# A change to a kernel

A Trainium2 kernel in raw Bass. Each change is traced through the code before it is run; then its result is given, and at the end why.

## The inputs

The reference program's inputs, by name, type and shape:

~~~text
x: float32 [64, 64, 1024]
itok_B_3_7: int32 [64]
itok_B_4_50: int32 [64]
L0_cond_A: float32 [8, 1024, 16]
L0_cond_B: float32 [8, 16, 1024]
L0_ffn_W_base: float32 [1024, 1024]
L0_ffn_b_base: float32 [1024]
L0_ffn_lora_A: float32 [16, 8, 1024]
L0_ffn_lora_B: float32 [16, 1024, 8]
L0_ffn_router_W: float32 [16, 1024]
L0_ffn_router_b: float32 [16]
L0_ffn_domain_prior: float32 [16]
L0_ffn_active: int32 [4]
L1_cond_A: float32 [64, 1024, 16]
L1_cond_B: float32 [64, 16, 1024]
L1_ffn_W: float32 [1024, 1024]
L1_ffn_b: float32 [1024]
L1_ffn_A: float32 [4, 8, 1024]
L1_ffn_Bm: float32 [4, 1024, 8]
L1_ffn_Wr: float32 [4, 1024]
~~~

## The kernel

This version passes the check below. Parts that the changes do not touch are left out, as marked.

~~~python
from contextlib import ExitStack
import concourse.bass as bass
from concourse import mybir
F32 = mybir.dt.float32
F32R = mybir.dt.float32r
BF16 = mybir.dt.bfloat16
I32 = mybir.dt.int32
ALU = mybir.AluOpType
ACT = mybir.ActivationFunctionType
AX = mybir.AxisListType
P = 128
D = 1024
KT = D // P
SEQS = 64
LEN = 64
RANK = 16
GROUP = 8
STEPS = SEQS // GROUP
TOK = GROUP * LEN
HALF = TOK // 2
HSEQ = GROUP // 2
HR_ = HSEQ * RANK
ADAPT0 = 8
EXP = 4
ER = 8
LR = EXP * ER
FC = EXP * (ER + 1)
HC = P + LR + 2
CH = 4
KC = KT // CH
TT = TOK // P
# ... lines 32 to 34 left out
WIDE = D + FC
WIDE_PARTS = ((slice(0, 384), 0), (slice(768, WIDE), 1), (slice(384, 768), 2))
F_PART = 1
F_AT = D - 768
QUARTERS = (2, 3, 0, 1)
EPS = 1e-12
L1ROWS = (slice(0, HR_), slice(HR_, P))
L0ROWS = (slice(HR_, P), slice(0, HR_))
E0ROWS = (slice(HR_, HR_ + LR), slice(0, LR))
E1ROWS = (slice(HR_ + LR, P), slice(LR, 2 * LR))
def two_layer_adapter_lora(nc, x_in, id0_row, all_ids, a0, b0_tab, ab1_tab, w0, w1, exp0, exp0_rows,
                           exp1_in, exp1_rows, bias, identity, marks, out):
    with ExitStack() as ctx:
        def sb(name, shape, dt=F32):
            return ctx.enter_context(nc.sbuf_tensor(name, shape, dt))
        def split(name, shape):
            return sb(name + "_hi", shape, F32R), sb(name + "_lo", shape, F32R)
        def sem(name):
# ... lines 53 to 75 stand in the diff
        sel = sb("sel", [P, 2, P], F32R)
        hsb = sb("hsb", [P, 2, P])
        hb = hsb[:, 1, LR:LR + 1]
        hts = tuple(t[:, 0:P] for t in c0s)
        hls = split("hls", [P, 2, P])
        f0s = sb("f0s", [P, 2, FC], F32R)
        f1s = sb("f1s", [P, 2, 2, FC], F32R)
        lp = sb("lp", [P, TT * P + HR_])
        lg = sb("lg", [P, TT, EXP])
        mx = sb("mx", [P, TT])
        ex = sb("ex", [P, TT, EXP])
        rs = sb("rs", [P, 2, TT])
        ident = sb("ident", [P, P])
        mark = sb("mark", [P, HALF + P], BF16)
        mask = mark[:, 0:HALF].rearrange("p (a t) -> p a t", a=1).to_broadcast([P, 2, HALF])
        adapter_of = mark[:, HALF:]
        idi = sb("idi", [P, 2, STEPS], I32)
        idf = sb("idf", [P, 2, STEPS])
        ids = sb("ids", [1, 2 * SEQS + EXP], I32)
        cb = sb("cb", [P, 2, EXP])
        bia = sb("bia", [P, 2, KT])
        bsum = sb("bsum", [P, KT])
# ... lines 98 to 115 stand in the diff
            sem(n) for n in ("ids_in", "ident_in", "marks_in", "exp0_in", "exp1_in", "rows_in", "a0_in"))
        w0_in = [sem(f"w0_in{i}") for i in range(KT)]
        w1_in = [sem(f"w1_in{i}") for i in range(KT)]
        x_in_sem = [sem(f"x_in{i}") for i in range(CH)]
        x0_in = [sem(f"x0_in{i}") for i in range(CH)]
# ... lines 121 to 132 stand in the diff
        b_hi, b_lo, a_hi, a_lo = (sem(n) for n in ("b_hi", "b_lo", "a_hi", "a_lo"))
        cm_done, c0_hi, c0_lo, sel_built, sel_done = (
            sem(n) for n in ("cm_done", "c0_hi", "c0_lo", "sel_built", "sel_done"))
        k1_hi, k1_lo, h_done, h_sum, h_copied, ht_done, ht_hi, ht_lo = (
            sem(n) for n in ("k1_hi", "k1_lo", "h_done", "h_sum", "h_copied", "ht_done", "ht_hi", "ht_lo"))
        m1_done, m1_hi, m1_lo, f1_lo = (sem(n) for n in ("m1_done", "m1_hi", "m1_lo", "f1_lo"))
        z_done, sm_step, exp_done, alpha_done, l_done, t_done, l_hi, l_lo = (
            sem(n) for n in ("z_done", "sm_step", "exp_done", "alpha_done", "l_done", "t_done", "l_hi", "l_lo"))
        z_sum, q_done, qm_done, c1_done, c1_hi, c1_lo = (
            sem(n) for n in ("z_sum", "q_done", "qm_done", "c1_done", "c1_hi", "c1_lo"))
        d_done, d_out = sem("d_done"), sem("d_out")
# ... lines 144 to 157 left out
        a_raw = abraw[:, :, 1, :].rearrange("p b (k r) -> p b k r", k=KT)
        def result_banks(last):
            return ps_d + [ps_p, ps_h] if last else ps_d
        def after_step(eng, signal, count):
            if not (isinstance(count, int) and count == 0):
                eng.wait_ge(signal, count)
        @block.sync
        def _(sp):
            def load_x(g, par, i):
                sp.dma_start(xraw[par][:, KC * i:KC * (i + 1), :],
                             x_in[bass.ds(g, 1), :, KC * i:KC * (i + 1), :]
                             .rearrange("a p k t -> p (a k) t")).then_inc(x_in_sem[i], 16)
            def values(first, count, limit):
                return nc.values_load_multi_w_load_instructions(
                    ids[0:1, bass.ds(first, count)], (mybir.EngineType.SP,), min_val=0, max_val=limit - 1)[1]
            def pick(g):
                return tuple(zip(values(g * GROUP, GROUP, ADAPT0), values(g * GROUP + SEQS, GROUP, SEQS)))
            def gather(picks, seqs):
                for b in seqs:
                    n0, n1 = picks[b]
                    sp.dma_start(b0raw[:, b, :],
                                 b0_tab[bass.ds(n0, 1)].rearrange("a p n -> p (a n)")).then_inc(gathered, 16)
                    sp.dma_start(abraw[:, b, :, :].rearrange("p a n -> p (a n)"),
# ... lines 181 to 212 stand in the diff
            def body(g, par, last):
                ahead = not (isinstance(g, int) and g >= STEPS - 2)
                if ahead:
                    picks = pick(g + 2)
                    sp.wait_ge(a_lo, g + 2)
                    gather(picks, range(GROUP))
                for i in range(CH):
                    sp.wait_ge(d_out, KT * g + KC * (i + 1))
                    sp.dma_start(out[bass.ds(g, 1), :, KC * i:KC * (i + 1), :]
                                 .rearrange("a p k t -> p (a k) t"),
                                 xraw[par][:, KC * i:KC * (i + 1), :]).then_inc(stored[i], 16)
                    if ahead and i > 0:
                        sp.wait_ge(stored[i - 1], 16 * g + 16)
                        load_x(g + 2, par, i - 1)
                if ahead:
                    sp.wait_ge(stored[CH - 1], 16 * g + 16)
                    load_x(g + 2, par, CH - 1)
            steps(sp, body, 3)
            for i in range(CH):
                sp.wait_ge(stored[i], 16 * STEPS)
        @block.tensor
        def _(pe):
            def product(acc, left, right, first=True, final=True):
                (lh, ll), (rh, rl) = left, right
                pe.matmul(acc, lh, rh, start=first, stop=False, skip_group_check=True)
                pe.matmul(acc, lh, rl, start=False, stop=False, skip_group_check=True)
                return pe.matmul(acc, ll, rh, start=False, stop=final, skip_group_check=True)
            def stacked(acc, high, low, right, first=True, final=True):
                n = right.shape[-1]
                pe.matmul(acc, high, right.rearrange("p a n -> p (a n)"), start=first, stop=False,
                          skip_group_check=True)
                return pe.matmul(acc[:, 0:n], low, right[:, 0, :], start=False, stop=final,
                                 skip_group_check=True)
            def part(pair, *index):
                return tuple(t[index] for t in pair)
            ALL = slice(None)
            def wide_product(n, adapters, weights, k):
                cols, at = WIDE_PARTS[n]
# ... lines 251 to 304 stand in the diff
                    high, low = (t[:, k, 1:3, :].rearrange("p a n -> p (a n)") for t in bst)
# ... lines 306 to 327 stand in the diff
                def route(layer, coefs, weights):
                    for j in range(TT):
                        if layer == 1 and j % 2 == 0:
                            pe.wait_ge(c1_lo, 2 * g + j // 2 + 1)
                        high, low = part(coefs, ALL, slice(j * P, (j + 1) * P))
                        mm = stacked(ps_z[:, j * 2 * FC:(j + 1) * 2 * FC], high, low,
                                     weights[:, j // 2, :, :] if layer else weights[:])
                    mm.then_inc(z_done, 1)
                def turn():
                    for j in range(TT):
                        at = j * P + (j // 2) * HR_
# ... lines 339 to 355 stand in the diff
                turn()
                wide(2, range(KT // 2, KT))
                product(ps_s[:], part(hts, ALL, ALL), part(k1, ALL, ALL), True, False)
                pe.wait_ge(l_lo, 4 * g + 2)
                for half in range(2):
                    cols = slice(half * HALF, (half + 1) * HALF)
                    mm = product(ps_s[:, cols], part(hls, ALL, half, ALL), part(k2, ALL, cols), False, True)
                mm.then_inc(q_done, 1)
                banks = result_banks(last)
                def from_layer0(m):
                    product(banks[m % len(banks)][:], part(m0s, ALL, slice(m * P, (m + 1) * P)), part(k1, ALL, ALL),
# ... lines 367 to 387 left out
                for m in range(KT):
                    if m >= len(banks):
                        pe.wait_ge(d_out, KT * g + (m + 1 - len(banks)))
                        from_layer0(m)
                    for half in range(2):
                        cols = slice(half * HALF, (half + 1) * HALF)
                        mm = product(banks[m % len(banks)][:, cols], part(m1x, ALL, half, slice(m * P, (m + 1) * P)),
                                     part(k2, ALL, cols), False, True)
                    mm.then_inc(d_done, 1)
            steps(pe, body)
        @block.scalar
        def _(act):
            def copy(dst, src):
                return act.activation(dst, src, ACT.Copy)
# ... lines 402 to 413 stand in the diff
                act.wait_ge(gathered, 16 * 2 * GROUP * (g + 1))
                for q in QUARTERS:
                    copy(b_quarter(bst[0], q), b_raw(q)).then_inc(b_hi, 1)
            def split_a(g):
                act.wait_ge(gathered, 16 * 2 * GROUP * (g + 1))
                copy(a1s[0][:].rearrange("p k (b r) -> p b k r", b=GROUP), a_raw).then_inc(a_hi, 1)
            def h_and_k1(g):
                act.wait_ge(h_sum, 2 * g + 2)
                copy(hsb[:, 1, HR_:HR_ + LR], hsb[:, 1, 0:LR]).then_inc(h_copied, 1)
                act.wait_ge(sel_done, g + 1)
                copy(k1[0][:], ps_s[:]).then_inc(k1_hi, 1)
# ... lines 425 to 482 stand in the diff
                if not first:
                    h_and_k1(g)
                if not last and not first:
                    split_b(g + 1)
                def wide_high(n):
                    cols, at = WIDE_PARTS[n]
                    width = min(cols.stop, D) - cols.start
                    act.wait_ge(m1_done, 3 * g + n + 1)
                    for half in range(2):
                        if n == F_PART:
                            copy(f1s[L1ROWS[half], half, 0, :], ps_d[at][L1ROWS[half], F_AT:F_AT + FC])
                        copy(m1x[0][L1ROWS[half], half, cols.start:cols.start + width],
                             ps_d[at][L1ROWS[half], 0:width]).then_inc(m1_hi, 1)
                def coef_high(layer):
                    act.wait_ge(t_done, 2 * g + layer + 1)
                    for half in range(2):
                        rows, cols = (E0ROWS, E1ROWS)[layer][half], slice(half * HALF, (half + 1) * HALF)
                        copy(k2[0][rows, cols], ps_t[rows, cols]).then_inc(l_hi, 1)
# ... lines 501 to 539 left out
        def _(dve):
            def low(dst, whole, high):
                return dve.tensor_tensor(dst, whole, high.bitcast(F32), ALU.subtract)
            def masked(g):
                dve.wait_ge(x_used, 2 * CH * (g + 1))
                dve.tensor_tensor(cm[:].rearrange("p (a t) -> p a t", a=2),
                                  ps_p[:].rearrange("p (a t) -> p a t", a=2), mask, ALU.mult).then_inc(cm_done, 1)
            def select(g):
                after_step(dve, sel_done, g)
                for half in range(2):
                    dve.tensor_scalar(sel[:, half, :], adapter_of, idf[:, half, bass.ds(g, 1)], None,
                                      ALU.is_equal).then_inc(sel_built, 1)
            def h_to_sbuf(g):
                whole = hsb[:].rearrange("p a n -> p (a n)")
                dve.wait_ge(h_done, g + 1)
                for half in range(2):
                    dve.tensor_reduce(whole[L1ROWS[half], 0:HC],
                                      ps_h[L1ROWS[1 - half], 0:2 * HC].rearrange("p (a n) -> p n a", a=2),
                                      AX.X, ALU.add).then_inc(h_sum, 1)
            def k1_low(g):
                dve.wait_ge(k1_hi, g + 1)
                low(k1[1][:], ps_s[:], k1[0][:]).then_inc(k1_lo, 1)
            def c0_low(g):
                dve.wait_ge(c0_hi, g + 1)
                low(c0s[1][:], cm[:], c0s[0][:]).then_inc(c0_lo, 1)
            def split_b(g):
# ... lines 566 to 576 stand in the diff
                    low(xs[1][:, KC * i:KC * (i + 1), :], xraw[par][:, KC * i:KC * (i + 1), HALF:],
                        xs[0][:, KC * i:KC * (i + 1), :]).then_inc(x_lo_dve, 1)
            for t in (*hls, f1s, *k2):
# ... lines 580 to 654 stand in the diff
                if not first:
                    h_to_sbuf(g)
                    k1_low(g)
                if not last and not first:
                    split_b(g + 1)
                def wide_low(n):
                    cols, at = WIDE_PARTS[n]
                    width = min(cols.stop, D) - cols.start
                    to = slice(cols.start, cols.start + width)
                    for half in range(2):
                        dve.wait_ge(m1_hi, 6 * g + 2 * n + half + 1)
                        low(m1x[1][L1ROWS[half], half, to], ps_d[at][L1ROWS[half], 0:width],
                            m1x[0][L1ROWS[half], half, to]).then_inc(m1_lo, 1)
# ... lines 668 to 670 left out
                def coef_low(layer):
                    for half in range(2):
                        rows, cols = (E0ROWS, E1ROWS)[layer][half], slice(half * HALF, (half + 1) * HALF)
                        dve.wait_ge(l_hi, 4 * g + 2 * layer + half + 1)
                        low(k2[1][rows, cols], ps_t[rows, cols], k2[0][rows, cols]).then_inc(l_lo, 1)
                def softmax(layer):
                    at = 9 * g + (4 if layer else 0)
# ... lines 678 to 696 left out
                    dve.tensor_reduce(rs[:, 0, :], ex[:], AX.X, ALU.add).then_inc(sm_step, 1)
                    dve.wait_ge(sm_step, at + 4)
                    dve.reciprocal(rs[:, 1, :], rs[:, 0, :]).then_inc(sm_step, 1)
                    dve.wait_ge(sm_step, at + 5)
# ... lines 701 to 704 left out
                    dve.wait_ge(alpha_done, 2 * g + layer + 1)
                    to = lp[:, HR_:HR_ + TT * P].rearrange("p (j e r) -> p j e r", j=TT, r=ER)[
                        :, :, layer * EXP:(layer + 1) * EXP, :]
                    dve.tensor_tensor(to, zs[:, :, :, 0:ER],
                                      lg[:].rearrange("p j (e a) -> p j e a", a=1)
                                      .to_broadcast([P, TT, EXP, ER]), ALU.mult).then_inc(l_done, 1)
                wide_low(0)
                dve.wait_ge(ht_hi, 3 * g + 3)
                low(hts[1][:], ps_t[:, 0:P], hts[0][:])
                for half in range(2):
# ... lines 715 to 722 stand in the diff
                if first:
                    split_b(g + 1)
                dve.wait_ge(q_done, g + 1)
                for half in range(2):
                    cols = slice(half * HALF, (half + 1) * HALF)
                    dve.scalar_tensor_tensor(out=ps_s[:, cols], in0=ps_s[:, cols], scalar=hb,
                                             in1=mark[:, 0:HALF], op0=ALU.add, op1=ALU.mult
                                             ).then_inc(qm_done, 1)
                    dve.wait_ge(qm_done, 2 * g + half + 1)
                    dve.tensor_tensor(cm[:, cols], cm[:, cols], ps_s[:, cols], ALU.add).then_inc(c1_done, 1)
                for half in range(2):
                    cols = slice(half * HALF, (half + 1) * HALF)
# ... lines 735 to 747 left out
                banks = result_banks(last)
                for m in range(KT):
                    dve.wait_ge(d_done, KT * g + m + 1)
                    dve.scalar_tensor_tensor(out=xraw[par][:, m, :], in0=banks[m % len(banks)][:],
                                             scalar=bsum[:, m:m + 1], in1=xraw[par][:, m, :],
                                             op0=ALU.add, op1=ALU.add).then_inc(d_out, 1)
# ... lines 754 to 759 left out
        def _(pool):
            def low(dst, whole, high):
                return pool.tensor_tensor(dst, whole, high.bitcast(F32), ALU.subtract)
            def split_x(g, par, half, chunks):
                for i in chunks:
                    pool.wait_ge(x_hi, 2 * CH * g + CH * half + i + 1)
                    low(xs[1][:, KC * i:KC * (i + 1), :],
                        xraw[par][:, KC * i:KC * (i + 1), half * HALF:(half + 1) * HALF],
                        xs[0][:, KC * i:KC * (i + 1), :]).then_inc(x_lo, 1)
            def split_a(g):
                pool.wait_ge(a_hi, g + 1)
# ... lines 771 to 788 stand in the diff
                    split_x(g + 1, 1 - par, 1, (0, 2))
                    split_a(g + 1)
            steps(pool, body)
def kernel(x, itok_B_3_7, itok_B_4_50, L0_cond_A, L0_cond_B, L0_ffn_W_base, L0_ffn_b_base, L0_ffn_lora_A,
           L0_ffn_lora_B, L0_ffn_router_W, L0_ffn_router_b, L0_ffn_domain_prior, L0_ffn_active, L1_cond_A,
           L1_cond_B, L1_ffn_W, L1_ffn_b, L1_ffn_A, L1_ffn_Bm, L1_ffn_Wr):
    import numpy as np
    import concourse.bacc as bacc
    from concourse.bass_utils import run_bass_kernel_spmd
    x, id0, id1, A0, B0, W0, b0, EA, EB, RW, Rb, prior, active, A1, B1, W1, b1, LA, LB, WR = (
# ... lines 799 to 829 left out
        "exp1_in": tiles(np.concatenate([LA, WR[:, None, :]], axis=1)).transpose(2, 3, 0, 1).reshape(P, -1),
        "exp1_rows": LB.transpose(0, 2, 1).reshape(LR, D),
        "bias": tiles(np.stack([b0, b1])).transpose(1, 0, 2),
# ... lines 833 to 846 left out
~~~

## The check

Each version is built for the chip and then run in the instruction-level simulator with its race detector on. The run must end, and the outputs must be finite and agree with the reference within bounds. A version can fail by a data race, a semaphore race, a deadlock, NaN or inf, wrong values, a read of memory that it has not written, or a refusal by the build. The simulator fills memory that was never written with NaN and refuses most reads of bytes that still belong to an earlier tile. The race detector takes semaphore waits and drains, with what follows from them, as order. Queue order serves between TensorE's matmuls and transposes, except in the row-tile case below; on another engine it does not order a compute instruction's write after an earlier compute instruction's read, whatever the distance. It also counts as data races, when nothing orders them, two engines on one PSUM bank and 32-partition quadrant, reads included; two matmuls from different row tiles of one tiling mode into one bank and quadrant; and two Pool instructions in which different Q7 cores both read or both write the same 16 partitions, the cores being counted from each operand's start partition. A wait on an engine's compute instruction covers its earlier compute instructions. Most reads of SBUF or PSUM bytes last written under another tensor's name are refused, padding included.

## Change 1, to the kernel above

~~~diff
--- before.py
+++ after.py
@@ -53,23 +53,32 @@
             return ctx.enter_context(nc.semaphore(name))
         def bank(name):
             return ctx.enter_context(nc.psum_tensor(name, [P, 512], F32))
-        xraw = [sb(f"xraw{i}", [P, KT, TOK]) for i in range(2)]
-        slots = [t[:, KC * i:KC * (i + 1), :].rearrange("p k t -> p (k t)") for t in xraw for i in range(CH)]
+        xraw0 = sb("xraw0", [P, KT, TOK])
+        xraw1_at = nc.sbuf_base
+        xraw = [xraw0, sb("xraw1", [P, KT, TOK])]
+        x_second = tuple(nc.alloc_sbuf_tensor_at(f"x_second_{n}", [P, KT, HALF], F32R,
+                                                 offset=xraw1_at + i * KT * HALF * 4)
+                         for i, n in enumerate(("hi", "lo")))
         xs = split("xs", [P, KT, HALF])
         abraw = sb("abraw", [P, GROUP, 2, SLOT])
         b0raw = sb("b0raw", [P, GROUP, SLOT])
         bst = split("bst", [P, KT, 4, HR_])
+        a1s_at = nc.sbuf_base
         a1s = split("a1s", [P, KT, GROUP * RANK])
+        w1s_hi_at = nc.sbuf_base
         w1s_hi = sb("w1s_hi", [P, KT, WIDE], F32R)
         w1s_at = nc.sbuf_base
         w1s = (w1s_hi, sb("w1s_lo", [P, KT, WIDE], F32R))
+        a0_plain = nc.alloc_sbuf_tensor_at("a0_plain", [P, KT, ADAPT0 * RANK], F32, offset=a1s_at)
+        w0_plain = nc.alloc_sbuf_tensor_at("w0_plain", [P, KT, WIDE], F32, offset=w1s_hi_at)
         w1_plain = nc.alloc_sbuf_tensor_at("w1_plain", [P, KT, WIDE], F32, offset=w1s_at)
         m0s = split("m0s", [P, D])
         hr = sb("hr", [P, KT, 2, HC], F32R)
-        m1x = split("m1x", [P, 2, D])
-        k1_at = nc.sbuf_base
+        m1x_hi = sb("m1x_hi", [P, 2, D], F32R)
+        m1x_lo_at = nc.sbuf_base
+        m1x = (m1x_hi, sb("m1x_lo", [P, 2, D], F32R))
+        rows_plain = nc.alloc_sbuf_tensor_at("rows_plain", [P, D], F32, offset=m1x_lo_at)
         k1 = split("k1", [P, TOK])
-        k1_plain = nc.alloc_sbuf_tensor_at("k1_plain", [P, D], F32, offset=k1_at)
         k2 = split("k2", [P, TOK])
         c0s = split("c0s", [P, TOK])
         cm = sb("cm", [P, TOK])
@@ -98,18 +107,15 @@
         hr_hi, hr_lo = hr[:, :, 0, :], hr[:, :, 1, :]
         exp1_hi, exp1_lo = (w[:, :, D:WIDE] for w in w1s)
         zs = hsb[:].rearrange("p a n -> p (a n)")[:, 0:TT * FC].rearrange("p (j e c) -> p j e c", j=TT, e=EXP)
-        a0raw = b0raw[:].rearrange("p b n -> p (b n)")
-        w0raw = slots
-        m0f = rows_raw = k1_plain[:]
+        a0raw = a0_plain[:].rearrange("p k n -> p (k n)")
+        w0raw = [w0_plain[:, k, 0:D] for k in range(KT)]
+        rows_raw = rows_plain[:]
         w1raw = [w1_plain[:, k, 0:D] for k in range(KT)]
         exp0_raw = lp[:, 0:EXP * PACK].rearrange("p (e n) -> p e n", e=EXP)
         exp0_zl = exp0_raw[:, :, 0:KT * (ER + 1)].rearrange("p e (k c) -> p e k c", k=KT)
         exp0_cols = exp0_raw[:, :, KT * (ER + 1):PACK - 2].rearrange("p e (k r) -> p e k r", k=KT)
         exp0_routerb, exp0_prior = exp0_raw[:, :, PACK - 2], exp0_raw[:, :, PACK - 1]
-        exp0s = (exp1_hi, exp1_lo)
         exp1_raw = cm[:, 0:KT * FC].rearrange("p (k c) -> p k c", c=FC)
-        a0s = a1s
-        w0s = w1s
         ps_p, ps_s, ps_z, ps_h, ps_t = (bank(n) for n in ("ps_p", "ps_s", "ps_z", "ps_h", "ps_t"))
         ps_d = [bank(f"ps_d{i}") for i in range(3)]
         ids_in, ident_in, marks_in, exp0_in, exp1_sem, rows_in, a0_in = (
@@ -121,12 +127,10 @@
         gathered = sem("gathered")
         stored = [sem(f"stored{i}") for i in range(CH)]
         init_done = sem("init_done")
-        a0_hi, a0_lo, small_hi, small_lo, rows_hi, rows_lo = (
-            sem(n) for n in ("a0_hi", "a0_lo", "small_hi", "small_lo", "rows_hi", "rows_lo"))
-        w0_hi, w0_lo, w0_used, w1_hi, w1_lo = (
-            sem(n) for n in ("w0_hi", "w0_lo", "w0_used", "w1_hi", "w1_lo"))
-        m0_done, m0_hi, m0_copy, m0_lo, m0t_done, m0t_hi, m0t_lo = (
-            sem(n) for n in ("m0_done", "m0_hi", "m0_copy", "m0_lo", "m0t_done", "m0t_hi", "m0t_lo"))
+        small_hi, small_lo, rows_hi, rows_lo, w1_hi, w1_lo = (
+            sem(n) for n in ("small_hi", "small_lo", "rows_hi", "rows_lo", "w1_hi", "w1_lo"))
+        m0_done, m0_hi, m0_lo, m0t_done, m0t_copied = (
+            sem(n) for n in ("m0_done", "m0_hi", "m0_lo", "m0t_done", "m0t_copied"))
         x_first_lo = sem("x_first_lo")
         bias_step, ln_done = sem("bias_step"), sem("ln_done")
         x_hi, x_lo, x_lo_dve, x_used = (sem(n) for n in ("x_hi", "x_lo", "x_lo_dve", "x_used"))
@@ -181,32 +185,16 @@
                                  ab1_tab[bass.ds(n1, 1)].rearrange("a p n -> p (a n)")).then_inc(gathered, 16)
             sp.dma_start(ids[:], all_ids).then_inc(ids_in, 16)
             sp.dma_start(a0raw, a0).then_inc(a0_in, 16)
-            for k in range(4):
+            for k in range(KT):
                 sp.dma_start(w0raw[k], w0[k]).then_inc(w0_in[k], 16)
             sp.wait_ge(ids_in, 16)
-            experts = values(2 * SEQS, EXP, 16)
-            for e, n in enumerate(experts):
-                sp.dma_start(exp0_raw[:, e, :], exp0[bass.ds(n, 1)].rearrange("a p n -> p (a n)")
-                             ).then_inc(exp0_in, 16)
-            picks = pick(0)
-            sp.wait_ge(a0_lo, 1)
-            gather(picks, range(GROUP))
+            gather(pick(0), range(GROUP))
             for k in range(KT):
-                if k < KT - 1:
-                    sp.wait_ge(w0_used, k + 1)
-                else:
-                    sp.wait_ge(m0_done, 1)
                 sp.dma_start(w1raw[k], w1[k]).then_inc(w1_in[k], 16)
-            sp.wait_ge(m0t_done, 1)
-            for e, n in enumerate(experts):
-                r0 = E0ROWS[0].start + e * ER
-                sp.dma_start(rows_raw[r0:r0 + ER, :],
-                             exp0_rows[bass.ds(n, 1)].rearrange("a r o -> (a r) o")).then_inc(rows_in, 16)
-            sp.dma_start(rows_raw[E1ROWS[0], :], exp1_rows).then_inc(rows_in, 16)
+            picks = pick(1)
+            sp.wait_ge(x_used, 2 * CH)
             for i in range(CH):
-                sp.wait_ge(w0_lo, CH + i + 1)
                 load_x(1, 1, i)
-            picks = pick(1)
             sp.wait_ge(b_lo, 4)
             sp.wait_ge(a_lo, 1)
             gather(picks, range(GROUP))
@@ -251,54 +239,56 @@
                 return product(ps_d[at][:, 0:cols.stop - cols.start], part(adapters, ALL, k, ALL),
                                part(weights, ALL, k, cols), k == 0, k == KT - 1)
             def project(g, half):
+                first = isinstance(g, int) and g == 0
+                source = x_second if first and half == 1 else xs
                 pe.wait_ge(b_lo, 4 * g + 2 * half + 2)
                 if half == 0:
                     after_step(pe, cm_done, g)
                 for kc in range(CH):
-                    if isinstance(g, int) and g == 0:
-                        pe.wait_ge((x_lo, x_first_lo)[half], kc + 1)
+                    if first:
+                        pe.wait_ge(x_first_lo, 2 * kc + half + 1)
                     elif half == 0:
-                        pe.wait_ge(x_lo, 6 * g - 2 + kc + 1)
+                        pe.wait_ge(x_lo, 6 * g - 6 + kc + 1)
                     elif kc % 2 == 0:
-                        pe.wait_ge(x_lo, 6 * g - 2 + CH + kc // 2 + 1)
+                        pe.wait_ge(x_lo, 6 * g - 6 + CH + kc // 2 + 1)
                     else:
                         pe.wait_ge(x_lo_dve, 2 * g - 2 + kc // 2 + 1)
                     for k in range(KC * kc, KC * (kc + 1)):
                         cols = tuple(t[:, k, 2 - 2 * half:4 - 2 * half, :].rearrange("p a n -> p (a n)")
                                      for t in bst)
-                        mm = product(ps_p[:, half * HALF:(half + 1) * HALF], cols, part(xs, ALL, k, ALL),
+                        mm = product(ps_p[:, half * HALF:(half + 1) * HALF], cols, part(source, ALL, k, ALL),
                                      k == 0, k == KT - 1)
                     mm.then_inc(x_used, 1)
             def stay_busy(count):
                 for _ in range(count):
                     pe.matmul(ps_z[:], k2[0][:, 0:P], k2[1][:], start=True, stop=True, skip_group_check=True)
+            def plain(acc, left, right, k):
+                return pe.matmul(acc, left, right, start=k == 0, stop=k == KT - 1, skip_group_check=True)
             pe.wait_ge(init_done, 1)
-            stay_busy(18)
-            pe.wait_ge(a0_lo, 1)
+            stay_busy(9)
+            pe.wait_ge(a0_in, 16)
             for k in range(KT):
-                pe.wait_ge(w0_lo, k + 1)
-                for n in (0, 2):
-                    mm = wide_product(n, a0s, w0s, k)
-                if k == 4:
-                    pe.wait_ge(small_lo, 1)
-                for f in range(2 * (k - 4), 2 * (k - 3)) if k >= 4 else ():
-                    wide_product(F_PART, a0s, w0s, f).then_inc(*((w0_used, 1) if f < KT - 1 else (m0_done, 1)))
-            stay_busy(3)
+                pe.wait_ge(w0_in[k], 16)
+                for n in range(2):
+                    plain(ps_d[n][:], a0_plain[:, k, :], w0raw[k][:, n * TOK:(n + 1) * TOK], k)
+            pe.wait_ge(exp0_in, 16 * EXP)
+            for k in range(KT):
+                mm = plain(ps_d[2][:, 0:FC], a0_plain[:, k, :], exp0_zl[:, :, k, :], k)
+            mm.then_inc(m0_done, 1)
+            stay_busy(9)
+            def turn_m0():
+                for banks, m0 in (((ps_s, ps_t), m0s[0]), ((ps_z, ps_h), m0s[1])):
+                    for k in range(KT):
+                        mm = pe.transpose(banks[k // 4][:, (k % 4) * P:(k % 4 + 1) * P],
+                                          m0[:, k * P:(k + 1) * P].bitcast(F32), ident[:])
+                    mm.then_inc(m0t_done, 1)
+            project(0, 0)
             pe.wait_ge(ident_in, 16)
-            def turn_m0(k):
-                to = ps_s if k < KT // 2 else ps_t
-                return pe.transpose(to[:, (k % 4) * P:(k % 4 + 1) * P], m0f[:, k * P:(k + 1) * P], ident[:])
-            for n in range(3):
-                pe.wait_ge(m0_copy, n + 1)
-                for k in ((0, 1, 2), (6, 7), (3, 4, 5))[n]:
-                    mm = turn_m0(k)
-            mm.then_inc(m0t_done, 1)
-            stay_busy(14)
-            project(0, 0)
+            pe.wait_ge(m0_lo, 2)
+            turn_m0()
             project(0, 1)
-            pe.wait_ge(m0t_lo, 2)
-            pe.wait_ge(small_lo, 4)
-            pe.wait_ge(init_done, 1)
+            pe.wait_ge(m0t_copied, 4)
+            pe.wait_ge(small_lo, 3)
             def body(g, par, last):
                 after_step(pe, h_sum, 2 * g)
                 for k in range(KT):
@@ -306,22 +296,20 @@
                     mm = stacked(ps_h[:, 0:2 * HC], high, low, hr[:, k, :, :],
                                  k == 0, k == KT - 1)
                 mm.then_inc(h_done, 1)
-                pe.wait_ge(sel_built, 2 * g + 2)
-                pe.wait_ge(c0_lo, g + 1)
-                after_step(pe, c1_done, 2 * g)
-                for half in range(2):
-                    cols = slice(half * HALF, (half + 1) * HALF)
-                    pe.matmul(ps_s[:, cols], sel[:, half, :], c0s[0][:, cols], start=True, stop=False,
-                              skip_group_check=True)
-                    mm = pe.matmul(ps_s[:, cols], sel[:, half, :], c0s[1][:, cols], start=False, stop=True,
-                                   skip_group_check=True)
-                mm.then_inc(sel_done, 1)
+                first = isinstance(g, int) and g == 0
+                def selected():
+                    pe.wait_ge(sel_built, 2 * g + 2)
+                    pe.wait_ge(c0_lo, g + 1)
+                    after_step(pe, c1_done, 2 * g)
+                    for half in range(2):
+                        cols = slice(half * HALF, (half + 1) * HALF)
+                        pe.matmul(ps_s[:, cols], sel[:, half, :], c0s[0][:, cols], start=True, stop=False,
+                                  skip_group_check=True)
+                        mm = pe.matmul(ps_s[:, cols], sel[:, half, :], c0s[1][:, cols], start=False, stop=True,
+                                       skip_group_check=True)
+                    mm.then_inc(sel_done, 1)
                 def wide(n, chunks=range(KT)):
                     for k in chunks:
-                        if isinstance(g, int) and g == 0 and n == 0:
-                            if k > 1:
-                                stay_busy(3)
-                            pe.wait_ge(w1_lo, k + 1)
                         mm = wide_product(n, a1s, w1s, k)
                     if k == KT - 1:
                         mm.then_inc(m1_done, 1)
@@ -339,17 +327,29 @@
                         mm = pe.transpose(ps_t[:, j * P:(j + 1) * P], lp[:, at:at + P], ident[:])
                     mm.then_inc(t_done, 1)
                 pe.wait_ge(a_lo, g + 1)
-                after_step(pe, d_out, KT * g)
-                wide(0)
+                if first:
+                    pe.wait_ge(m0_lo, 3)
+                    for k in range(KT):
+                        pe.wait_ge(w1_lo, k + 1)
+                        for n in range(2):
+                            mm = wide_product(n, a1s, w1s, k)
+                            if k == KT - 1:
+                                mm.then_inc(m1_done, 1)
+                        if k == KT - 2:
+                            selected()
+                else:
+                    selected()
+                    after_step(pe, d_out, KT * g)
+                    wide(0)
                 pe.wait_ge(h_copied, g + 1)
                 after_step(pe, l_lo, 4 * g)
                 pe.transpose(ps_t[:, 0:P], hsb[:, 0, :], ident[:])
                 pe.transpose(ps_t[:, P:2 * P], hsb[:, 1, :], ident[:]).then_inc(ht_done, 1)
                 pe.wait_ge(k1_lo, g + 1)
-                pe.wait_ge(m0_lo, len(WIDE_PARTS))
                 after_step(pe, l_done, 2 * g)
                 route(0, k1, f0s)
-                wide(1)
+                if not first:
+                    wide(1)
                 wide(2, range(KT // 2))
                 pe.wait_ge(l_done, 2 * g + 1)
                 pe.wait_ge(ht_lo, g + 1)
@@ -402,12 +402,8 @@
             def split_x(g, par, half, chunks=range(CH)):
                 n = 2 * g + half
                 for i in chunks:
-                    if isinstance(g, int) and g == 0:
-                        act.wait_ge(x0_in[i], 16)
-                    else:
-                        act.wait_ge(x_in_sem[i], 16 * g)
-                    if not (isinstance(n, int) and n == 0):
-                        act.wait_ge(x_used, CH * n + (i + 1 - CH))
+                    act.wait_ge(x_in_sem[i], 16 * g)
+                    act.wait_ge(x_used, CH * n + (i + 1 - CH))
                     copy(xs[0][:, KC * i:KC * (i + 1), :],
                          xraw[par][:, KC * i:KC * (i + 1), half * HALF:(half + 1) * HALF]).then_inc(x_hi, 1)
             def split_b(g):
@@ -425,58 +421,42 @@
             def c0_high(g):
                 act.wait_ge(cm_done, g + 1)
                 copy(c0s[0][:], cm[:]).then_inc(c0_hi, 1)
-            act.wait_ge(a0_in, 16)
-            copy(a0s[0][:].rearrange("p k n -> p (k n)"), a0raw).then_inc(a0_hi, 1)
-            for k in range(KT):
-                if k == 4:
-                    act.wait_ge(exp0_in, 16 * EXP)
-                    copy(exp0s[0].rearrange("p k (e c) -> p e k c", e=EXP), exp0_zl).then_inc(small_hi, 1)
-                    copy(hr_hi[:, :, P:P + LR].rearrange("p k (e r) -> p e k r", e=EXP), exp0_cols
-                         ).then_inc(small_hi, 1)
-                act.wait_ge(w0_in[k], 16)
-                copy(w0s[0][:, k, 0:D], w0raw[k]).then_inc(w0_hi, 1)
+            act.wait_ge(exp0_in, 16 * EXP)
+            copy(hr_hi[:, :, P:P + LR].rearrange("p k (e r) -> p e k r", e=EXP), exp0_cols
+                 ).then_inc(small_hi, 1)
             act.wait_ge(bias_step, 1)
             act.activation(cb[:, 1, :], cb[:, 0, :], ACT.Ln).then_inc(ln_done, 1)
-            def m0_high(n):
-                cols, at = WIDE_PARTS[n]
-                width = min(cols.stop, D) - cols.start
-                to = slice(cols.start, cols.start + width)
-                if n == F_PART:
-                    copy(f0s[:, 0, :], ps_d[at][:, F_AT:F_AT + FC])
-                copy(m0s[0][:, to], ps_d[at][:, 0:width]).then_inc(m0_hi, 1)
-            split_x(0, 0, 0, range(CH))
+            act.wait_ge(ln_done, 1)
+            act.activation(ex[:, 0, :], cb[:, 1, :], ACT.Exp)
+            act.wait_ge(exp1_sem, 32)
+            copy(exp1_hi, exp1_raw).then_inc(small_hi, 1)
+            copy(hr_hi[:, :, P + LR:P + LR + 1], bia[:, 0, :].rearrange("p (k a) -> p k a", a=1)
+                 ).then_inc(small_hi, 1)
+            act.wait_ge(rows_in, 16 * (EXP + 1))
+            for half in range(2):
+                copy(m1x[0][L0ROWS[half], half, :], rows_raw[L0ROWS[0], :]).then_inc(rows_hi, 1)
+            for i in range(CH):
+                act.wait_ge(x0_in[i], 16)
+                for half, dst in enumerate((xs, x_second)):
+                    copy(dst[0][:, KC * i:KC * (i + 1), :],
+                         xraw[0][:, KC * i:KC * (i + 1), half * HALF:(half + 1) * HALF]).then_inc(x_hi, 1)
+            split_b(0)
             act.wait_ge(m0_done, 1)
-            for n in range(3):
-                act.wait_ge(m0_copy, n + 1)
-                m0_high(n)
-            act.wait_ge(m0t_done, 1)
-            for h, src in enumerate((ps_s, ps_t)):
-                copy(hr_hi[:, 4 * h:4 * h + 4, 0:P], src[:].rearrange("p (k n) -> p k n", n=P)
-                     ).then_inc(m0t_hi, 1)
-            split_b(0)
-            split_x(0, 0, 1, [0, 1])
+            for n in range(2):
+                copy(m0s[0][:, n * TOK:(n + 1) * TOK], ps_d[n][:]).then_inc(m0_hi, 1)
+            copy(f0s[:, 0, :], ps_d[2][:, 0:FC]).then_inc(m0_hi, 1)
+            split_a(0)
             for k in range(KT):
                 act.wait_ge(w1_in[k], 16)
                 copy(w1s[0][:, k, 0:D], w1raw[k]).then_inc(w1_hi, 1)
-                if k == 0:
-                    split_x(0, 0, 1, [2, 3])
                 if k == 1:
-                    act.wait_ge(exp1_sem, 32)
-                    copy(exp1_hi, exp1_raw).then_inc(small_hi, 1)
-                    copy(hr_hi[:, :, P + LR:P + LR + 1], bia[:, 0, :].rearrange("p (k a) -> p k a", a=1)
-                         ).then_inc(small_hi, 1)
-                if k == 2:
-                    split_a(0)
+                    for n, (dst, banks) in enumerate(((hr_hi, (ps_s, ps_t)), (hr_lo, (ps_z, ps_h)))):
+                        act.wait_ge(m0t_done, n + 1)
+                        for h in range(2):
+                            copy(dst[:, 4 * h:4 * h + 4, 0:P], banks[h][:].rearrange("p (k n) -> p k n", n=P)
+                                 ).then_inc(m0t_copied, 1)
                 if k == 4:
                     c0_high(0)
-            def experts_high():
-                act.wait_ge(rows_in, 16 * (EXP + 1))
-                for half in range(2):
-                    copy(m1x[0][L0ROWS[half], half, :], rows_raw[L0ROWS[0], :]).then_inc(rows_hi, 1)
-            act.wait_ge(ln_done, 1)
-            act.activation(ex[:, 0, :], cb[:, 1, :], ACT.Exp)
-            experts_high()
-            act.wait_ge(rows_lo, 2)
             h_and_k1(0)
             def body(g, par, last):
                 first = isinstance(g, int) and g == 0
@@ -566,11 +546,6 @@
                 for n, q in enumerate(QUARTERS):
                     dve.wait_ge(b_hi, 4 * g + n + 1)
                     low(b_quarter(bst[1], q), b_raw(q), b_quarter(bst[0], q)).then_inc(b_lo, 1)
-            def split_first_x(chunks):
-                for i in chunks:
-                    dve.wait_ge(x_hi, CH + i + 1)
-                    low(xs[1][:, KC * i:KC * (i + 1), :], xraw[0][:, KC * i:KC * (i + 1), HALF:],
-                        xs[0][:, KC * i:KC * (i + 1), :]).then_inc(x_first_lo, 1)
             def split_x_odd(g, par, chunks):
                 for i in chunks:
                     dve.wait_ge(x_hi, 2 * CH * g + CH + i + 1)
@@ -580,75 +555,53 @@
                 dve.memset(t[:].bitcast(F32), 0.0)
             dve.memset(hr[:, :, :, HC - 1:HC].bitcast(F32), 0.0)
             dve.memset(hsb[:, 1, :], 0.0).then_inc(init_done, 1)
-            dve.wait_ge(a0_hi, 1)
-            low(a0s[1][:].rearrange("p k n -> p (k n)"), a0raw, a0s[0][:].rearrange("p k n -> p (k n)")
-                ).then_inc(a0_lo, 1)
-            for k in range(KT):
-                if k == 4:
-                    dve.wait_ge(small_hi, 2)
-                    dve.tensor_scalar(cb[:, 0, :], exp0_prior, EPS, None, ALU.add).then_inc(bias_step, 1)
-                    low(exp0s[1].rearrange("p k (e c) -> p e k c", e=EXP), exp0_zl,
-                        exp0s[0].rearrange("p k (e c) -> p e k c", e=EXP)).then_inc(small_lo, 1)
-                    low(hr_lo[:, :, P:P + LR].rearrange("p k (e r) -> p e k r", e=EXP), exp0_cols,
-                        hr_hi[:, :, P:P + LR].rearrange("p k (e r) -> p e k r", e=EXP)).then_inc(small_lo, 1)
-                dve.wait_ge(w0_hi, k + 1)
-                low(w0s[1][:, k, 0:D], w0raw[k], w0s[0][:, k, 0:D]).then_inc(w0_lo, 1)
-            dve.wait_ge(m0_done, 1)
-            for n in range(3):
-                cols, at = WIDE_PARTS[n]
-                width = min(cols.stop, D) - cols.start
-                dve.tensor_copy(m0f[:, cols.start:cols.start + width], ps_d[at][:, 0:width]).then_inc(m0_copy, 1)
-            for i, n in enumerate(range(3)):
-                cols, at = WIDE_PARTS[n]
-                width = min(cols.stop, D) - cols.start
-                to = slice(cols.start, cols.start + width)
-                dve.wait_ge(m0_hi, i + 1)
-                if n == F_PART:
-                    low(f0s[:, 1, :], ps_d[at][:, F_AT:F_AT + FC], f0s[:, 0, :])
-                low(m0s[1][:, to], ps_d[at][:, 0:width], m0s[0][:, to]).then_inc(m0_lo, 1)
-            for h, src in enumerate((ps_s, ps_t)):
-                dve.wait_ge(m0t_hi, h + 1)
-                low(hr_lo[:, 4 * h:4 * h + 4, 0:P], src[:].rearrange("p (k n) -> p k n", n=P),
-                    hr_hi[:, 4 * h:4 * h + 4, 0:P]).then_inc(m0t_lo, 1)
+            dve.wait_ge(small_hi, 1)
+            dve.tensor_scalar(cb[:, 0, :], exp0_prior, EPS, None, ALU.add).then_inc(bias_step, 1)
+            low(hr_lo[:, :, P:P + LR].rearrange("p k (e r) -> p e k r", e=EXP), exp0_cols,
+                hr_hi[:, :, P:P + LR].rearrange("p k (e r) -> p e k r", e=EXP)).then_inc(small_lo, 1)
+            dve.wait_ge(ln_done, 1)
+            dve.tensor_tensor(cb[:, 0, :], cb[:, 1, :], exp0_routerb, ALU.add).then_inc(bias_step, 1)
+            dve.wait_ge(small_hi, 3)
+            low(exp1_lo, exp1_raw, exp1_hi).then_inc(small_lo, 1)
+            low(hr_lo[:, :, P + LR:P + LR + 1], bia[:, 0, :].rearrange("p (k a) -> p k a", a=1),
+                hr_hi[:, :, P + LR:P + LR + 1]).then_inc(small_lo, 1)
+            dve.tensor_tensor(bsum[:], bia[:, 0, :], bia[:, 1, :], ALU.add).then_inc(bias_step, 1)
             dve.wait_ge(marks_in, 32)
             dve.tensor_copy(idf[:], idi[:]).then_inc(bias_step, 1)
+            for i, half in enumerate((1, 0)):
+                dve.wait_ge(rows_hi, i + 1)
+                low(m1x[1][L0ROWS[half], half, :], rows_raw[L0ROWS[0], :], m1x[0][L0ROWS[0], 0, :]
+                    ).then_inc(rows_lo, 1)
+            for i in range(CH):
+                for half, dst in enumerate((xs, x_second)):
+                    dve.wait_ge(x_hi, 2 * i + half + 1)
+                    low(dst[1][:, KC * i:KC * (i + 1), :],
+                        xraw[0][:, KC * i:KC * (i + 1), half * HALF:(half + 1) * HALF],
+                        dst[0][:, KC * i:KC * (i + 1), :]).then_inc(x_first_lo, 1)
             split_b(0)
-            split_first_x((0, 1))
+            for n in range(2):
+                cols = slice(n * TOK, (n + 1) * TOK)
+                dve.wait_ge(m0_hi, n + 1)
+                low(m0s[1][:, cols], ps_d[n][:], m0s[0][:, cols]).then_inc(m0_lo, 1)
+            dve.wait_ge(m0_hi, 3)
+            low(f0s[:, 1, :], ps_d[2][:, 0:FC], f0s[:, 0, :]).then_inc(m0_lo, 1)
+            dve.wait_ge(small_lo, 3)
+            dve.wait_ge(bias_step, 4)
+            dve.memset(lp[:], 0.0).then_inc(init_done, 1)
+            dve.wait_ge(a_hi, 1)
+            low(a1s[1][:].rearrange("p k (b r) -> p b k r", b=GROUP), a_raw,
+                a1s[0][:].rearrange("p k (b r) -> p b k r", b=GROUP)).then_inc(a_lo, 1)
             for k in range(KT):
                 dve.wait_ge(w1_hi, k + 1)
                 low(w1s[1][:, k, 0:D], w1raw[k], w1s[0][:, k, 0:D]).then_inc(w1_lo, 1)
-                if k == 0:
-                    split_first_x((2, 3))
-                if k == 1:
-                    dve.wait_ge(small_hi, 4)
-                    low(exp1_lo, exp1_raw, exp1_hi).then_inc(small_lo, 1)
-                    low(hr_lo[:, :, P + LR:P + LR + 1], bia[:, 0, :].rearrange("p (k a) -> p k a", a=1),
-                        hr_hi[:, :, P + LR:P + LR + 1]).then_inc(small_lo, 1)
-                if k == 2:
-                    dve.wait_ge(a_hi, 1)
-                    low(a1s[1][:].rearrange("p k (b r) -> p b k r", b=GROUP), a_raw,
-                        a1s[0][:].rearrange("p k (b r) -> p b k r", b=GROUP)).then_inc(a_lo, 1)
                 if k == 3:
-                    dve.wait_ge(bias_step, 2)
-                    dve.wait_ge(small_lo, 3)
                     masked(0)
                     select(0)
                 if k == 4:
                     h_to_sbuf(0)
+                if k == 5:
                     c0_low(0)
-            def routing_constants():
-                dve.tensor_tensor(bsum[:], bia[:, 0, :], bia[:, 1, :], ALU.add).then_inc(bias_step, 1)
-                dve.wait_ge(ln_done, 1)
-                dve.tensor_tensor(cb[:, 0, :], cb[:, 1, :], exp0_routerb, ALU.add).then_inc(bias_step, 1)
-                dve.wait_ge(bias_step, 4)
-                dve.memset(lp[:], 0.0).then_inc(init_done, 1)
-                dve.wait_ge(init_done, 2)
-            def experts_low():
-                dve.wait_ge(rows_hi, 2)
-                for half in range(2):
-                    low(m1x[1][L0ROWS[half], half, :], rows_raw[L0ROWS[0], :], m1x[0][L0ROWS[0], 0, :]
-                        ).then_inc(rows_lo, 1)
-            experts_low()
+            dve.wait_ge(init_done, 2)
             k1_low(0)
             def body(g, par, last):
                 first = isinstance(g, int) and g == 0
@@ -715,8 +668,6 @@
                     rows = E0ROWS[half]
                     ins = low(hls[1][rows, half, :], ps_t[rows, P:2 * P], hls[0][rows, half, :])
                 ins.then_inc(ht_lo, 1)
-                if first:
-                    routing_constants()
                 softmax(0)
                 wide_low(1)
                 coef_low(0)
@@ -771,18 +722,24 @@
                 low(a1s[1][:].rearrange("p k (b r) -> p b k r", b=GROUP), a_raw,
                     a1s[0][:].rearrange("p k (b r) -> p b k r", b=GROUP)).then_inc(a_lo, 1)
             pool.dma_start(ident[:], identity).then_inc(ident_in, 16)
-            pool.wait_ge(w0_in[0], 16)
-            for k in range(CH, KT):
-                pool.dma_start(w0raw[k], w0[k]).then_inc(w0_in[k], 16)
+            pool.wait_ge(ids_in, 16)
+            experts = nc.values_load_multi_w_load_instructions(
+                ids[0:1, bass.ds(2 * SEQS, EXP)], (mybir.EngineType.Pool,), min_val=0, max_val=15)[1]
+            for e, n in enumerate(experts):
+                pool.dma_start(exp0_raw[:, e, :], exp0[bass.ds(n, 1)].rearrange("a p n -> p (a n)")
+                               ).then_inc(exp0_in, 16)
+            pool.dma_start(exp1_raw.rearrange("p k c -> p (k c)"), exp1_in).then_inc(exp1_sem, 16)
+            pool.dma_start(bia[:], bias).then_inc(exp1_sem, 16)
             pool.dma_start(mark[:], marks).then_inc(marks_in, 16)
             pool.dma_start(idi[:], id0_row).then_inc(marks_in, 16)
+            for e, n in enumerate(experts):
+                r0 = E0ROWS[0].start + e * ER
+                pool.dma_start(rows_raw[r0:r0 + ER, :],
+                               exp0_rows[bass.ds(n, 1)].rearrange("a r o -> (a r) o")).then_inc(rows_in, 16)
+            pool.dma_start(rows_raw[E1ROWS[0], :], exp1_rows).then_inc(rows_in, 16)
             for i in range(CH):
-                pool.wait_ge(w0_lo, i + 2)
                 pool.dma_start(xraw[0][:, KC * i:KC * (i + 1), :], x_in[0, :, KC * i:KC * (i + 1), :]
                                ).then_inc(x0_in[i], 16)
-            pool.dma_start(exp1_raw.rearrange("p k c -> p (k c)"), exp1_in).then_inc(exp1_sem, 16)
-            pool.dma_start(bia[:], bias).then_inc(exp1_sem, 16)
-            split_x(0, 0, 0, range(CH))
             def body(g, par, last):
                 if not last:
                     split_x(g + 1, 1 - par, 0, range(CH))
~~~

### Trace

1. Hunks in order.
- Allocation: `x_second` hi/lo over `xraw1`; `a0_plain` over `a1s_hi`; `w0_plain` over `w1s_hi`; `rows_plain` over `m1x_lo`. `k1_plain` goes.
- Views: `a0raw`, `w0raw`, `rows_raw` use the new names.
- Semaphores: the `a0_hi/lo`, `w0_hi/lo/used`, `m0_copy` and `m0t_hi/lo` groups go; `m0t_copied` comes.
- SP: all eight w0 loads, gather 0, w1 loads without waits, then `x_used` 8 before `load_x(1, 1, i)`.
- PE: `project` gets a second source and new counts; M0 comes from plain fp32 matmuls; 16 transposes go to `ps_s`, `ps_t`, `ps_z`, `ps_h`; step 0 interleaves wide 0 and 1 with `selected()`.
- ACT: new prologue with expert rows, both x halves, M0 copies and `hr` copies.
- DVE: matching low parts, expert rows in half order (1, 0), `lp` memset moved.
- Pool: expert, bias, mark, row and x0 DMAs; its first `split_x` goes.

2. Overlay sizes. `xraw1` is 8·512·4 = 16384 B per partition; each `x_second` is 8·256·4 = 8192 B, at offsets 0 and 8192. `a0_plain` is 8·128·4 = 4096 B, exactly `a1s_hi`. `w0_plain` matches `w1s_hi`. `rows_plain` is 1024·4 = 4096 B, exactly `m1x_lo[:, 0, :]`. Allocated totals do not grow.

3. Can x1 land on `x_second` too early? ACT and DVE write it, and PE reads it in `project(0, 1)` after `x_first_lo` reaches 2·kc + 2. Each project gives four `x_used`, and SP waits for 8, the last chunk of the second. The wait `sp.wait_ge(x_used, 2 * CH)` orders the load behind every read.

4. Are a0 and w0 overwritten under PE? ACT writes `a1s[0]` and `w1s[0][:, k, 0:D]` only after `act.wait_ge(m0_done, 1)`, whose increment is on the last M0 matmul. The early `exp1_hi` write touches columns D:WIDE, while PE reads 0:D of `w0_plain`. Later `a1s` and `w1s` reads follow writes under those names. The w1 DMAs write columns 0:D of the low tensor, apart from `exp1_lo`. No fault.

5. M0 operands: `a0_plain[:, k, :]` is fp32 [128, 128], `w0raw` gives 512 columns (one bank), and `exp0_zl[:, :, k, :]` gives 4·9 = 36 columns, written by DMA before `exp0_in` 64. Both matmul operands are fp32 in SBUF and the output is in PSUM, so they are legal.

6. Expert rows. Pool DMAs fill partitions 64:96 and 96:128 of `rows_raw`; ACT waits for `rows_in` 80, five DMAs. ACT then writes `m1x_hi[64:128, 0]` (`rows_hi` 1) and `m1x_hi[0:64, 1]` (`rows_hi` 2). DVE runs `for i, half in enumerate((1, 0))`:
- i = 0: waits `rows_hi` 1, reads `rows_raw[64:128]` and `m1x_hi[64:128, 0]`, writes `m1x_lo[0:64, 1]`, increments `rows_lo` to 1.
- i = 1: waits `rows_hi` 2, reads `rows_raw[64:128]`, writes `m1x_lo[64:128, 0]`.
ACT reads are covered: its second read of the rows ends before `rows_hi` 2. The first DVE output is at byte offset 4096 in partitions 0:64, so it misses the rows.

7. The write at i = 1 covers exactly the bytes that i = 0 reads. What orders that write after the earlier read? The only wait between is `dve.wait_ge(rows_hi, 2)`. ACT's second copy waits on nothing of DVE, so `rows_hi` 2 can arrive before the i = 0 subtract has finished, or even started. Nothing waits for `rows_lo` 1 there. By the stated check, DVE queue order does not put a write after an earlier read. Before the change the rows lay over `k1`, disjoint from `m1x`, and the later `k1` overwrite was guarded by `act.wait_ge(rows_lo, 2)`. Reversing the halves gives the right issue order but no completion order. This is an unordered read and write on every schedule. The in-place use within i = 1 is not the issue.

8. `lp` and `cm` reuse. `lp[:]` is zeroed after `small_lo` 3, `bias_step` 4 and `m0_hi` 3. Those cover the DVE reads, the ACT reads through `small_hi`, and the PE reads through `m0_done`. `small_lo` counts the expert columns, `exp1_lo` and the bias column, so the `cm` write in `masked(0)` is covered also. These self-waits are of the kind missing in step 7.

9. PSUM. ACT and DVE read `ps_d[n]` in turn by `m0_hi` n + 1. PE writes `ps_d` again after `m0_lo` 3. ACT copies `ps_s`/`ps_t` at `m0t_done` 1 while PE may write `ps_z`/`ps_h`, other banks. The body starts after `m0t_copied` 4. `m1_done` gets 1 and 2 from the joint loop and 3 from `wide(2)`.

10. Counts. Pool now gives six `x_lo` for x1: four for half 0 and two for half 1. `6 * g - 6 + kc + 1` gives 1..4 at g = 1, then 5 and 6; at g = 7 it starts at 37, after 36 earlier increments. `x_hi` is 8 after x0, and Pool asks for 9 onward.

11. Cycle check at g = 0. `selected()` comes after `w1_lo` 7 and needs `c0_lo`. DVE issues c0_low in k = 5 after `c0_hi`, which ACT gives in k = 4 after `cm_done` from DVE's k = 3. `h_to_sbuf(0)` needs `h_done`, which PE gives before any `w1_lo` wait. ACT's `m0t_done` waits depend on `m0_lo` 2, issued by DVE before its w1 loop. No cycle forms.

12. Weighing: spaces, counts and the other overlays close. The write of `m1x_lo[64:128, 0]` over `rows_raw`, still being read by the preceding DVE subtract, has no semaphore order and is met in the prologue. Values would probably still be right, so the race detector should report it first. The forecast is a data race.

Verdict before the run: it fails with a data race (chance of passing: 6 in 100).

### Result

The version passed the check. It also gave the right result on a Trainium2 chip.

## Why change 1 passed

A near version failed with a data race:

~~~text
RaceCondition: Single-core race (core 0)
READ(m1x_hi) without proper synchronization with prior op WRITE(m1x_hi) which is Activation instruction #7, but this READ is only synchronized with Activation instructions through #6.
Prior Instruction I-2995 : ACT Activation out=[dt.float32r@m1x_hi_set+131072:[[2048, 64], [1, 1024]]] in=[dt.float32@rows_plain_54_set+65536:[[1024, 64], [1, 1024]], 0, 1, 0] func=ActivationFunctionType.Copy  update:S[rows_hi]++1
[cut]
~~~

From that version to this one (the hunks that bear on the fault; 5 others are left out):

~~~diff
--- before.py
+++ after.py
@@ -434,5 +434,5 @@
                  ).then_inc(small_hi, 1)
             act.wait_ge(rows_in, 16 * (EXP + 1))
-            for half in (1, 0):
+            for half in range(2):
                 copy(m1x[0][L0ROWS[half], half, :], rows_raw[L0ROWS[0], :]).then_inc(rows_hi, 1)
             for i in range(CH):
~~~

The easiest place to break is the expert rows. DVE takes `enumerate((1, 0))`, and both subtracts read `m1x[0][L0ROWS[0], 0, :]`. The first waits only for `rows_hi` 1, so ACT must write `m1x_hi[64:128, 0]` first. `for half in range(2):` on ACT does that.

The near version ran ACT as `(1, 0)`. Its first increment came from `m1x_hi[0:64, 1]`, and the rows DVE reads came from ACT #7. Its message reports that `READ(m1x_hi)`, with ACT synchronised only through #6. Offset 131072 is partition 64 at 2048 elements per partition.

The second subtract writes `m1x_lo[64:128, 0]` over `rows_raw`, which the first read. `rows_hi` 2 covers both ACT reads. No printed semaphore orders the two DVE instructions. The Trainium skill's page on VectorE's perf modes models a Vector instruction as held, until every earlier one has finished, when its output starts in another quadrant than the last output into that memory. Here the outputs start at partitions 0 and then 64, so the second is held. That supports the chip pass. Why the detector passed the pair, no message shows.

The trace in hindsight. Step 7 went wrong. It found `dve.wait_ge(rows_hi, 2)` to be the only wait between the subtracts, and concluded "an unordered read and write on every schedule". It went by the stated check and, for the chip, never compared output start partitions. `L0ROWS[half]` with `(1, 0)` gives 0:64 and then 64:128, which meets the skill page's condition for a held instruction. The stated check, which between two DVE instructions names only waits and drains as order, points the other way.

Step 8 likened the `lp` self-waits to a missing one here; by the stated check the likeness is fair, since both cases are a DVE write over an earlier DVE read. Step 12 ranked the race first on the strength of step 7. Step 6 had the ACT order and both `rows_hi` counts right, and its pairing of `rows_hi` 1 with the write of `m1x_hi[64:128, 0]` is what the near version lacked, as its message shows.

To carry over. When expert rows are overlaid on a buffer that two Vector instructions then fill, match each `rows_hi` count to the half ACT wrote; for the chip, compare the two outputs' start quadrants before calling the write over the earlier read unordered, and for the check put a wait or an explicit drain between them.
